# A change to a kernel

A Trainium2 kernel in Tile for eight cores. Each change is traced through the code before it is run; then its result is given, and at the end why.

## The inputs

From the reference program:

~~~python
kernel_name = 'mk_seq_postln_d1_jaxref_r4_4009cc'
~~~

The reference program's inputs, by name, type and shape, before any split over the cores:

~~~text
L0_attn_x: bfloat16 [2, 4096, 256]
L0_attn_sin: bfloat16 [1024, 16]
L0_attn_cos: bfloat16 [1024, 16]
L0_attn_decay: bfloat16 [16, 2, 1]
L0_attn_Wq: bfloat16 [256, 256]
L0_attn_Wv: bfloat16 [256, 256]
L0_attn_Wo: bfloat16 [256, 256]
L0_attn_Wg: bfloat16 [256, 256]
L0_attn_ln_g: bfloat16 [256]
L0_attn_ln_b: bfloat16 [256]
L0_ffn_gate_W: bfloat16 [256, 8]
L0_ffn_W1: bfloat16 [8, 256, 512]
L0_ffn_b1: bfloat16 [8, 512]
L0_ffn_W2: bfloat16 [8, 512, 256]
L0_ffn_b2: bfloat16 [8, 256]
~~~

## The kernel

This version passes the check below.

~~~python
import itertools
import numpy as np
import ml_dtypes
import concourse.bass as bass
import concourse.libnrt as libnrt
import concourse.replica_groups as rgroups
from concourse import mybir
F = mybir.dt.float32
B = mybir.dt.bfloat16
I32 = mybir.dt.int32
U32 = mybir.dt.uint32
ACT = mybir.ActivationFunctionType
ALU = mybir.AluOpType
AX = mybir.AxisListType
C = 56
CP = 64
CH = [2, 2, 2, 2]
EPS = 1e-5
_A = [("id", 128), ("hm", 32), ("bit", 7), ("one", 1), ("e8", 8)]
_B = [("dg", 128), ("off", 128), ("tri", 128), ("io", 64), ("id2", 128)]
def _offsets(spec):
    o, n = {}, 0
    for k, w in spec:
        o[k] = slice(n, n + w)
        n += w
    return o, n
def _tables():
    p = np.arange(128)
    v = {
        "id": np.eye(128),
        "hm": np.stack([(j * 8 + p // 16)[:, None] == np.arange(16)[None] for j in range(2)], 1).reshape(128, 32),
        "bit": np.stack([((127 - p) >> b) & 1 for b in range(7)], 1),
        "one": np.full((128, 1), 1.0 / 256),
        "e8": np.tile(np.arange(8), (128, 1)),
        "dg": np.eye(128) - 1.0 / 256,
        "off": np.full((128, 128), -1.0 / 256),
        "tri": p[:, None] < p[None, :],
        "io": np.tile(np.where(np.arange(64) < C, np.arange(64) + 1, 300), (128, 1)),
        "id2": 2 * np.eye(128),
    }
    return [np.concatenate([np.asarray(v[k], np.float32) for k, _ in s], 1).astype(ml_dtypes.bfloat16) for s in (_A, _B)]
def _carry_masks():
    m = np.zeros((8, 128, 3, 8), np.float32)
    for r in range(8):
        for k in range(3):
            s = r % 4 - 1 - k
            if s >= 0:
                m[r, :, k, (r // 4) * 4 + s] = 1.0
    return m.reshape(8, 128 * 24)
def _phys(arm, r):
    return libnrt.logical_to_physical_core_id(arm.logical - arm.logical % 8 + r, arm.node_id_4)
def _mask(arm, s, r):
    return rgroups.get_dma_mask_from_physical(_phys(arm, s), _phys(arm, r))
def input_shard_spec():
    return {"L0_attn_x": ("core_a", ("core_b", "hbm"), None)}
def kernel(tc, ins, outs):
    nc = tc.nc
    V, S, G, T = nc.vector, nc.scalar, nc.gpsimd, nc.tensor
    x = ins["L0_attn_x"]
    out = outs[0]
    pid = nc.gpsimd.partition_id()
    ta, tb = _tables()
    ca_d = nc.inline_tensor(ta)
    cb_d = nc.inline_tensor(tb)
    msk_d = nc.inline_tensor(_carry_masks())
    (oa, na), (ob_, nb_) = _offsets(_A), _offsets(_B)
    N8 = len(CH)
    with tc.sbuf_pool(name="sb", bufs=1) as sb, tc.sbuf_pool(name="wk", bufs=3) as wk, \
            tc.psum_pool(name="ps", bufs=2) as ps:
        eall = sb.tile([128, 8, 2], F, name="eall")
        every = sb.tile([128, 8, 8 * 256], B, name="every")
        xt = sb.tile([128, 8, 256], B, name="xt")
        csa = sb.tile([128, na], B, name="csa")
        csb = sb.tile([128, nb_], B, name="csb")
        K = {k: csa[:, s] for k, s in oa.items()}
        K.update({k: csb[:, s] for k, s in ob_.items()})
        dec = sb.tile([128, 32], B, name="dec")
        wr = {n: sb.tile([128, 2, 256], B, name="r" + n) for n in ("Wv", "Wq", "Wg", "Wo")}
        rows = sb.tile([36, 128], B, name="rows")
        gw = sb.tile([128, 2, 8], B, name="gw")
        b2r = sb.tile([64, 256], B, name="b2r")
        cmask = sb.tile([128, 3, 8], F, name="cmask")
        W1 = sb.tile([128, 8, 2, 512], B, name="W1")
        W2 = sb.tile([128, 8, 4, 256], B, name="W2")
        def wload(eng, n):
            eng.dma_start(wr[n][:], ins["L0_attn_" + n][:].rearrange("(k p) d -> p k d", p=128))
        nc.sync.dma_start(dec[:], ins["L0_attn_decay"][:].rearrange("h a b -> (h a b)").unsqueeze(0).to_broadcast([128, 32]))
        nc.scalar.dma_start(csa[:], ca_d[:])
        nc.sync.dma_start(xt[:, 0:4], x[0, 0:512, :].rearrange("(b p) d -> p b d", p=128))
        nc.scalar.dma_start(xt[:, 4:8], x[0, 512:1024, :].rearrange("(b p) d -> p b d", p=128))
        wload(nc.sync, "Wv")
        wload(nc.scalar, "Wq")
        wload(nc.sync, "Wg")
        nc.scalar.dma_start(csb[:], cb_d[:])
        wload(nc.sync, "Wo")
        nc.sync.dma_start(rows[0:32], ins["L0_ffn_b1"][:].rearrange("e (c p) -> (e c) p", p=128))
        nc.sync.dma_start(rows[32:34], ins["L0_attn_ln_g"][:].rearrange("(c p) -> c p", p=128))
        nc.sync.dma_start(rows[34:36], ins["L0_attn_ln_b"][:].rearrange("(c p) -> c p", p=128))
        nc.sync.dma_start(gw[:], ins["L0_ffn_gate_W"][:].rearrange("(k p) e -> p k e", p=128))
        ident = K["id"]
        E = mybir.EngineType
        sbt = lambda n, shp, dt=F: sb.tile(shp, dt, name=n)
        mh, warm, wz = sbt("mh", [128, 1]), sbt("warm", [128, 1]), sbt("wz", [128, 512], B)
        sq, fb, R, Q = sbt("sq", [128, 10, 16]), sbt("fb", [128, 7, 16]), sbt("R", [128, 4, 16]), sbt("Q", [128, 8, 16])
        Pb, zb = sbt("Pb", [128, 8, 16], B), sbt("zb", [128, 2, 16], B)
        lamc, lk, tmp16, eloc = sbt("lamc", [128, 2]), sbt("lk", [128, 2]), sbt("tmp16", [128, 2, 16]), sbt("eloc", [128, 2])
        tl, tk = sbt("tl", [128, 2, 16]), sbt("tk", [128, 2, 16])
        coef, cols, gb, nb1 = sbt("coef", [128, 2, 8]), sbt("cols", [128, 36]), sbt("gb", [128, 4]), sbt("nb1", [128, 32])
        WoG, WoB, Ig = (sbt(n, [128, 2, 264], B) for n in ("WoG", "WoB", "Ig"))
        ones, gsn, e8 = sbt("ones", [128, 128], B), sbt("gsn", [128, 8]), sbt("e8", [128, 8])
        xT = sbt("xT", [128, 2, 1024], B)
        wT = {n: sbt("t" + n, [128, 2, 256], B) for n in ("Wv", "Wq", "Wg")}
        most = sbt("most", [128, 1])
        mall = sbt("mall", [128, 8, 1])
        every2 = nc.dram_tensor("every2", [N8, 8, 128, 512], B)
        one1, cnt = sbt("one1", [128, 1], B), sbt("cnt", [1, 64])
        st = sbt("st", [128, 2, 1024])
        carry = sbt("carry", [128, 2])
        hTs = [sbt("hT%d" % i, [128, 4, 2, CP], B) for i in range(8)]
        hm = K["hm"].rearrange("p (j h) -> p j h", j=2)
        bits = K["bit"].unsqueeze(2).to_broadcast([128, 7, 16])
        lam0 = dec[:].rearrange("p (h a) -> p h a", a=2)[:, :, 1]
        def bank(tag, shp, dt=F):
            return ps.tile(shp, dt, name=tag, bufs=3 if tag == "fa" else 1 if tag == "po" else 2)
        def rsq(o, v, shp):
            V.tensor_scalar(o, v, EPS, None, ALU.add)
            G.tensor_tensor(o, o, mh[:].to_broadcast(shp), ALU.pow)
        def cp(eng, dst, src):
            if eng is S:
                S.copy(dst, src)
            else:
                eng.tensor_copy(dst, src)
        def transposes(dst, srcs, eng, tag):
            p = bank(tag, [128, 4, 128], B)
            for i, s_ in enumerate(srcs):
                T.transpose(p[:, i], s_, ident)
            cp(eng, dst, p[:, 0:len(srcs)])
        def wtrans(n, eng, tag):
            transposes(wT[n][:].rearrange("p k (c q) -> p k c q", q=128).rearrange("p k c q -> p (k c) q"),
                       [wr[n][:, c, k * 128:k * 128 + 128] for k in range(2) for c in range(2)], eng, tag)
        def transposes2(b0, eng, tag):
            p = bank(tag, [128, 2, 2, 128], B)
            for k in range(2):
                for b in range(2):
                    T.transpose(p[:, k, b], xt[:, b0 + b, k * 128:k * 128 + 128], ident)
            cp(eng, xT[:, :, b0 * 128:b0 * 128 + 256], p[:].rearrange("p k b q -> p k (b q)"))
        with tc.collective(replica_groups=[list(range(8))], shared_outs=[eall[:], every[:], mall[:], every2[:]], sems=8) as cc:
          with tc.manual_schedule(engines={E.PE, E.DVE, E.Activation, E.Pool, E.SP}):
            V.memset(wz[:], 0.0)
            G.memset(warm[:], 0.0)
            S.activation(warm[:], warm[:], ACT.Tanh)
            pw = bank("ph", [128, 512])
            for _ in range(8):
                T.matmul(pw[:], wz[:, 0:128], wz[:], start=True, stop=True)
            G.memset(b2r[:], 0.0)
            G.dma_start(cmask[:].rearrange("p a b -> p (a b)"), msk_d[bass.ds(pid, 1), :].rearrange("o (p c) -> (o p) c", p=128))
            for b in range(2):
                nc.sync.dma_start(b2r[b * 32:b * 32 + 8], ins["L0_ffn_b2"][:])
            G.memset(mh[:], -0.5)
            G.memset(ones[:], -1.0)
            G.memset(one1[:], 1.0)
            G.memset(most[:], 0.0)
            G.memset(Ig[:], 0.0)
            for h in hTs:
                G.memset(h[:, :, :, C:], 0.0)
            V.tensor_tensor(sq[:, 1], lam0, lam0, ALU.mult)
            V.tensor_copy(sq[:, 0], lam0)
            V.memset(Q[:, 7], 1.0)
            for b in range(1, 4):
                V.tensor_tensor(sq[:, b + 1], sq[:, b], sq[:, b], ALU.mult)
            V.scalar_tensor_tensor(fb[:, 0:4], sq[:, 0:4], 1.0, bits[:, 0:4], ALU.subtract, ALU.mult)
            V.tensor_tensor(sq[:, 5], sq[:, 4], sq[:, 4], ALU.mult)
            V.tensor_scalar(fb[:, 0:4], fb[:, 0:4], 1.0, None, ALU.add)
            V.tensor_tensor(sq[:, 6], sq[:, 5], sq[:, 5], ALU.mult)
            V.tensor_tensor(R[:, 0:2], fb[:, 0:2], fb[:, 2:4], ALU.mult)
            V.tensor_tensor(sq[:, 7], sq[:, 6], sq[:, 6], ALU.mult)
            V.scalar_tensor_tensor(fb[:, 4:7], sq[:, 4:7], 1.0, bits[:, 4:7], ALU.subtract, ALU.mult)
            V.tensor_tensor(sq[:, 8], sq[:, 7], sq[:, 7], ALU.mult)
            V.tensor_copy(Q[:, 6], sq[:, 7])
            V.tensor_scalar(fb[:, 4:7], fb[:, 4:7], 1.0, None, ALU.add)
            V.tensor_tensor(sq[:, 9], sq[:, 8], sq[:, 8], ALU.mult)
            V.tensor_tensor(Q[:, 4:6], Q[:, 6:8], sq[:, 8].unsqueeze(1).to_broadcast([128, 2, 16]), ALU.mult)
            V.tensor_tensor(R[:, 0:2], R[:, 0:2], fb[:, 4:6], ALU.mult)
            V.tensor_tensor(R[:, 2], R[:, 0], fb[:, 6], ALU.mult)
            V.tensor_tensor(Q[:, 0:4], Q[:, 4:8], sq[:, 9].unsqueeze(1).to_broadcast([128, 4, 16]), ALU.mult)
            V.tensor_tensor(R[:, 3], R[:, 1], R[:, 2], ALU.mult)
            V.tensor_tensor(tl[:], hm, sq[:, 0].unsqueeze(1).to_broadcast([128, 2, 16]), ALU.mult)
            V.tensor_tensor(Pb[:], Q[:], R[:, 3].unsqueeze(1).to_broadcast([128, 8, 16]), ALU.mult)
            transposes2(0, S, "py")
            wtrans("Wv", S, "ph")
            zp = bank("fa", [128, 2, 16])
            for k in range(2):
                for j in range(8):
                    T.matmul(zp[:, k], xt[:, j, k * 128:k * 128 + 128], Pb[:, j], start=j == 0, stop=j == 7)
            V.tensor_copy(zb[:], zp[:])
            wtrans("Wq", S, "py")
            ep = bank("fa", [128, 2, 16])
            for j in range(2):
                for k in range(2):
                    T.matmul(ep[:, j], wT["Wv"][:, k, j * 128:j * 128 + 128], zb[:, k], start=k == 0, stop=k == 1)
            V.tensor_tensor(tmp16[:], ep[:], hm, ALU.mult)
            V.tensor_reduce(eloc[:], tmp16[:], AX.X, ALU.add)
            inc = cc.remote_dma_broadcast_einops(eall[:], eloc[:], remote_sem=cc.sems[0], repeat="R p f -> S p R f")
            cc.wait_inc(cc.sems[0], inc, acquire=[eall[:]])
            wtrans("Wg", S, "ph")
            pc = bank("py", [128, 4, 128], B)
            T.transpose(pc[:, 0, 0:36], rows[:], ident[0:36, 0:36])
            po = bank("ph", [128, 4, 128], B)
            for k in range(2):
                for c in range(2):
                    T.transpose(po[:, k * 2 + c], wr["Wo"][:, c, k * 128:k * 128 + 128], ident)
            V.tensor_reduce(lamc[:], tl[:], AX.X, ALU.add)
            V.tensor_tensor(tk[:], hm, sq[:, 9].unsqueeze(1).to_broadcast([128, 2, 16]), ALU.mult)
            V.tensor_copy(cols[:], pc[:, 0, 0:36])
            V.tensor_reduce(lk[:], tk[:], AX.X, ALU.add)
            V.tensor_scalar(gb[:], cols[:, 32:36], 0.5, None, ALU.mult)
            V.tensor_tensor(lk[:], lk[:], lk[:], ALU.mult)
            for j in range(2):
                V.scalar_tensor_tensor(coef[:, j], cmask[:, 2], lk[:, j:j + 1], cmask[:, 1], ALU.mult, ALU.add)
            for j in range(2):
                V.scalar_tensor_tensor(coef[:, j], coef[:, j], lk[:, j:j + 1], cmask[:, 0], ALU.mult, ALU.add)
            pg = bank("py", [128, 2, 8])
            for k in range(2):
                for c in range(2):
                    T.matmul(pg[:, k], wr["Wo"][:, c, k * 128:k * 128 + 128], gw[:, c], start=c == 0, stop=c == 1)
            def fold(w, o):
                for k in range(2):
                    sc = gb[:, o + k:o + k + 1]
                    S.activation(w[:, k, 0:256], po[:, 2 * k:2 * k + 2].rearrange("p a b -> p (a b)"), ACT.Copy, scale=sc)
                    S.activation(w[:, k, 256:264], pg[:, k], ACT.Copy, scale=sc)
            for k in range(2):
                G.tensor_copy(Ig[:, k, k * 128:k * 128 + 128], ident)
                G.tensor_copy(Ig[:, k, 256:264], gw[:, k])
            G.tensor_scalar(nb1[:], cols[:, 0:32], -1.0, None, ALU.mult)
            G.tensor_copy(e8[:], K["e8"])
            for e, h in enumerate(hTs):
                G.tensor_copy(h[:, :, :, C], cols[:, e * 4:e * 4 + 4].unsqueeze(2).to_broadcast([128, 4, 2]))
            D = [dict() for _ in CH]
            first = [sum(CH[:i]) for i in range(N8)]
            def recv_carry():
                ct = sb.tile([128, 2, 8], F, name="ct")
                V.tensor_tensor(ct[:], eall[:].rearrange("p r j -> p j r"), coef[:], ALU.mult)
                V.tensor_reduce(carry[:], ct[:], AX.X, ALU.add)
                V.tensor_copy(W1[:, 0, 0, 0:2], eall[:, 0])
                for e in range(0, 8, 2):
                    for k in range(2):
                        nc.sync.dma_start(W1[:, e:e + 2, k], ins["L0_ffn_W1"][e:e + 2, k * 128:k * 128 + 128, :].rearrange("e p h -> p e h"))
                    nc.sync.dma_start(W2[:, e:e + 2], ins["L0_ffn_W2"][e:e + 2].rearrange("e (c p) d -> p e c d", p=128))
            def pre(ci):
                d = D[ci]
                NB, b0 = CH[ci], first[ci]
                n = NB * 128
                ts = slice(b0 * 128, b0 * 128 + n)
                tg = ("fa", "ph", "py", "fa")[ci]
                if ci:
                    transposes2(b0, S, tg)
                    yield
                pgt = bank(tg, [128, 2, n])
                for j in range(2):
                    for k in range(2):
                        T.matmul(pgt[:, j], wT["Wg"][:, k, j * 128:j * 128 + 128], xT[:, k, ts], start=k == 0, stop=k == 1)
                g2 = sb.tile([128, 2, n], B, name="g2_%d" % ci)
                th = wk.tile([128, 2, n], B, name="th", bufs=2)
                S.activation(th[:], pgt[:], ACT.Tanh, scale=0.5)
                d["g2"] = g2
                d["cx"] = cx = sb.tile([128, NB, 264], F, name="cx_%d" % ci)
                yield
                V.scalar_tensor_tensor(g2[:], th[:], 1.0, pgt[:], ALU.add, ALU.mult)
                yield
                for b in range(NB):
                    pb = bank(tg, [128, 264])
                    for j in range(2):
                        T.matmul(pb[:], xT[:, j, (b0 + b) * 128:(b0 + b) * 128 + 128], Ig[:, j], start=j == 0, stop=False)
                    for j in range(2):
                        T.matmul(pb[:], g2[:, j, b * 128:b * 128 + 128], WoB[:, j], start=False, stop=j == 1)
                    S.copy(cx[:, b], pb[:])
                    yield
            def front(ci):
                d = D[ci]
                NB, b0 = CH[ci], first[ci]
                n = NB * 128
                ts = slice(b0 * 128, b0 * 128 + n)
                g2, cx = d["g2"], d["cx"]
                def proj(w):
                    p = ps.tile([128, 2, n], F, name="fa", bufs=3)
                    for j in range(2):
                        for k in range(2):
                            T.matmul(p[:, j], wT[w][:, k, j * 128:j * 128 + 128], xT[:, k, ts], start=k == 0, stop=k == 1)
                    return p
                y = wk.tile([128, 2, n], B, name="y", bufs=2)
                z1 = wk.tile([128, 2, n], B, name="z1", bufs=2)
                sy = wk.tile([128, 2, n], B, name="sy", bufs=2)
                pv = proj("Wv")
                for j in range(2):
                    ini = carry[:, j:j + 1] if ci == 0 else st[:, j, b0 * 128 - 1:b0 * 128]
                    V.tensor_tensor_scan(st[:, j, ts], lamc[:, j:j + 1].to_broadcast([128, n]), pv[:, j], ini, ALU.mult, ALU.add)
                yield
                pq = proj("Wq")
                V.tensor_tensor(y[:], pq[:], st[:, :, ts], ALU.mult)
                yield
                pcn = ps.tile([128, 2, n], F, name="fa", bufs=3)
                for j in range(2):
                    for k in range(2):
                        T.matmul(pcn[:, j], K["dg"] if k == j else K["off"], y[:, k], start=k == 0, stop=k == 1)
                S.activation(sy[:], pcn[:], ACT.Square)
                V.tensor_tensor(z1[:], pcn[:], g2[:], ALU.mult)
                yield
                pst = ps.tile([128, NB], F, name="fa", bufs=3)
                for b in range(NB):
                    for j in range(2):
                        T.matmul(pst[:, b:b + 1], sy[:, j, b * 128:b * 128 + 128], K["one"], start=j == 0, stop=j == 1)
                ry = wk.tile([128, NB], F, name="ry")
                rsq(ry[:], pst[:], [128, NB])
                pas = []
                for b in range(NB):
                    pa = ps.tile([128, 264], F, name="fa", bufs=3)
                    for j in range(2):
                        T.matmul(pa[:], z1[:, j, b * 128:b * 128 + 128], WoG[:, j], start=j == 0, stop=j == 1)
                    pas.append(pa)
                yield
                r = wk.tile([128, NB, 264], F, name="r", bufs=2)
                mv = wk.tile([128, NB, 2], F, name="mv")
                lg = wk.tile([128, NB, 8], F, name="lg")
                bst = wk.tile([128, NB, V.BN_STATS_DIM], F, name="bst")
                for b in range(NB):
                    V.scalar_tensor_tensor(r[:, b], pas[b][:], ry[:, b:b + 1], cx[:, b], ALU.mult, ALU.add)
                for b in range(NB):
                    V.bn_stats(bst[:, b], r[:, b, 0:256])
                for b in range(NB):
                    V.bn_aggr(mv[:, b], bst[:, b])
                for b in range(NB):
                    V.scalar_tensor_tensor(lg[:, b], gsn[:], mv[:, b, 0:1], r[:, b, 256:264], ALU.mult, ALU.add)
                r1 = wk.tile([128, NB], F, name="r1")
                rsq(r1[:], mv[:, :, 1], [128, NB])
                m8 = wk.tile([128, NB, 8], F, name="m8")
                i8 = wk.tile([128, NB, 8], U32, name="i8")
                for b in range(NB):
                    V.max(m8[:, b], lg[:, b])
                for b in range(NB):
                    V.max_index(i8[:, b], m8[:, b], lg[:, b])
                ix = wk.tile([128, NB, 2], F, name="ix")
                V.tensor_copy(ix[:], i8[:, :, 0:2])
                M = wk.tile([128, NB, 2, 8], F, name="M")
                V.tensor_tensor(M[:], e8[:].unsqueeze(1).unsqueeze(1).to_broadcast([128, NB, 2, 8]),
                                ix[:].unsqueeze(3).to_broadcast([128, NB, 2, 8]), ALU.is_equal)
                mk = wk.tile([128, NB, 8], B, name="mk")
                V.tensor_tensor(mk[:], M[:, :, 0], M[:, :, 1], ALU.add)
                yield
                prk2 = ps.tile([128, 2, NB, 8], F, name="fa", bufs=3)
                prk = prk2[:, 0]
                T.matmul(prk.rearrange("p a b -> p (a b)"), K["tri"], mk[:].rearrange("p a b -> p (a b)"), start=True, stop=True)
                T.matmul(prk2[0:1, 1].rearrange("p a b -> p (a b)"), one1[:], mk[:].rearrange("p a b -> p (a b)"), start=True, stop=True)
                rkb = wk.tile([128, NB, 8], B, name="rkb")
                V.scalar_tensor_tensor(rkb[:], prk, 1.0, mk[:], ALU.add, ALU.mult)
                S.copy(cnt[:, b0 * 8:(b0 + NB) * 8], prk2[0:1, 1].rearrange("p a b -> p (a b)"))
                nm = wk.tile([128, NB], F, name="nm")
                V.scalar_tensor_tensor(nm[:], mv[:, :, 0], -1.0, r1[:], ALU.mult, ALU.mult)
                x1 = wk.tile([128, NB, 256], B, name="x1", bufs=4)
                for b in range(NB):
                    S.activation(x1[:, b], r[:, b, 0:256], ACT.Identity, bias=nm[:, b:b + 1], scale=r1[:, b:b + 1])
                io = K["io"].unsqueeze(1).to_broadcast([128, 8, CP])
                Sds = []
                for b in range(NB):
                    Sd = wk.tile([128, 8, CP], B, name="Sd")
                    V.tensor_tensor(Sd[:], io, rkb[:, b].unsqueeze(2).to_broadcast([128, 8, CP]), ALU.is_equal)
                    Sds.append(Sd)
                Sw = wk.tile([128, NB, 8, CP], B, name="Sw", bufs=4)
                XS = [wk.tile([128, 8, NB, C], B, name="XS%d" % k) for k in range(2)]
                ST = wk.tile([128, NB, 4, 128], B, name="ST", bufs=4)
                d.update(x1=x1, XS=XS, ST=ST)
                yield
                for b in range(NB):
                    Sd = Sds[b]
                    for k in range(2):
                        px = ps.tile([128, 8, C], F, name="fa", bufs=3)
                        T.matmul(px[:], x1[:, b, k * 128:k * 128 + 128], Sd[:, :, 0:C], start=True, stop=True)
                        cp(S if k else V, XS[k][:, :, b], px[:])
                    yield
                bc8 = lambda a: a.unsqueeze(2).to_broadcast([128, NB, 8])
                d8 = wk.tile([128, NB, 8], F, name="d8")
                V.tensor_tensor(d8[:], m8[:], m8[:, :, 0:1].to_broadcast([128, NB, 8]), ALU.subtract)
                V.tensor_tensor(d8[:], d8[:], bc8(r1[:]), ALU.mult)
                ex = wk.tile([128, NB, 8], F, name="ex")
                S.activation(ex[:], d8[:], ACT.Exp)
                Z = wk.tile([128, NB], F, name="Z")
                V.tensor_reduce(Z[:], ex[:], AX.X, ALU.add)
                den = wk.tile([128, NB], F, name="den")
                V.scalar_tensor_tensor(den[:], Z[:], 1e-8, ex[:, :, 0], ALU.mult, ALU.add)
                V.tensor_tensor(den[:], den[:], ex[:, :, 1], ALU.add)
                V.reciprocal(den[:], den[:])
                w12 = wk.tile([128, NB, 2], F, name="w12")
                V.tensor_tensor(w12[:], ex[:, :, 0:2], den[:].unsqueeze(2).to_broadcast([128, NB, 2]), ALU.mult)
                V.tensor_tensor(M[:], M[:], w12[:].unsqueeze(3).to_broadcast([128, NB, 2, 8]), ALU.mult)
                cw = wk.tile([128, NB, 8], F, name="cw")
                V.tensor_tensor(cw[:], M[:, :, 0], M[:, :, 1], ALU.add)
                for b in range(NB):
                    G.tensor_tensor(Sw[:, b], Sds[b][:], cw[:, b].unsqueeze(2).to_broadcast([128, 8, CP]), ALU.mult)
                G.tensor_copy(Sw[:, :, :, C], cw[:])
                cwb = wk.tile([128, NB, 32], B, name="cwb", bufs=4)
                G.memset(cwb[:], 0.0)
                G.tensor_copy(cwb[:, :, 0:8], cw[:])
                co = wk.tile([128, NB, 8], B, name="co", bufs=4)
                G.tensor_scalar(co[:], rkb[:], float(C), None, ALU.is_gt)
                G.tensor_tensor(co[:], co[:], cw[:], ALU.mult)
                d.update(Sw=Sw, cwb=cwb, co=co)
                yield
            def scatter(ci):
                d, NB = D[ci], CH[ci]
                ST, Sw, cwb = d["ST"], d["Sw"], d["cwb"]
                for b in range(NB):
                    transposes(ST[:, b], [Sw[:, b, 2 * q:2 * q + 2].rearrange("p a b -> p (a b)") for q in range(4)], S, "fa")
                    yield
                pct = ps.tile([32 * NB, 128], B, name="fa", bufs=3)
                T.transpose(pct[:], cwb[:].rearrange("p a b -> p (a b)"), ident)
                d["cwT"] = wk.tile([32 * NB, 128], B, name="cwT", bufs=4)
                S.copy(d["cwT"][:], pct[:])
                yield
            def first_layer(ci, e):
                d, NB = D[ci], CH[ci]
                if e == 0:
                    d["ye"] = wk.tile([128, 4, NB, 256], B, name="ye", bufs=4)
                w = NB * C
                ph = ps.tile([128, 4, w], F, name="ph")
                for c in range(4):
                    for k in range(2):
                        T.matmul(ph[:, c], W1[:, e, k, c * 128:c * 128 + 128], d["XS"][k][:, e].rearrange("p a b -> p (a b)"), start=k == 0, stop=k == 1)
                V.tensor_tensor(hTs[e][:, :, 0:NB, 0:C], ph[:].rearrange("p c (b s) -> p c b s", s=C),
                                nb1[:, e * 4:e * 4 + 4].unsqueeze(2).unsqueeze(3).to_broadcast([128, 4, NB, C]), ALU.max)
            def second_layer(ci, q, blocks, eng):
                d = D[ci]
                n = len(blocks)
                py = ps.tile([128, n, 256], F, name="py")
                for b in blocks:
                    for c in range(4):
                        for i in range(2):
                            T.matmul(py[i * 64:i * 64 + 64, b - blocks[0]], hTs[2 * q + i][:, c, b], W2[:, 2 * q + i, c], start=c == 0, stop=c == 3)
                cp(eng, d["ye"][:, q, blocks[0]:blocks[0] + n], py[:])
            def combine(ci, blocks, tag, dst=None):
                d = D[ci]
                n, g0 = len(blocks), first[ci] + blocks[0]
                last = n < CH[ci]
                if dst is not None:
                    ob = dst
                elif ci < 2:
                    ob = wk.tile([128, n, 256], B, name="ob")[:]
                    d["ob"] = ob
                else:
                    ob = every[:, 0, g0 * 256:(g0 + n) * 256].rearrange("p (b d) -> p b d", d=256)
                mv2 = wk.tile([128, n, 2], F, name="mv2")
                po2 = bank(tag, [128, n, 256])
                for k, b in enumerate(blocks):
                    T.matmul(po2[:, k], K["id2"], d["x1"][:, b], start=True, stop=False)
                    T.matmul(po2[:, k], d["cwT"][b * 32:b * 32 + 32], b2r[b * 32:b * 32 + 32], start=False, stop=False)
                    for q in range(4):
                        T.matmul(po2[:, k], d["ST"][:, b, q], d["ye"][:, q, b], start=False, stop=q == 3)
                    bst = wk.tile([128, V.BN_STATS_DIM], F, name="bst2")
                    V.bn_stats(bst[:], po2[:, k])
                    V.bn_aggr(mv2[:, k], bst[:])
                    yield
                r2 = wk.tile([128, n], F, name="r2")
                rsq(r2[:], mv2[:, :, 1], [128, n])
                yield
                if last:
                    V.tensor_scalar(ob[:, 0, :], po2[:, 0], mv2[:, 0, 0:1], r2[:, 0:1], ALU.subtract, ALU.mult)
                else:
                    nm2 = wk.tile([128, n], F, name="nm2")
                    V.scalar_tensor_tensor(nm2[:], mv2[:, :, 0], -1.0, r2[:], ALU.mult, ALU.mult)
                    for k in range(n):
                        S.activation(ob[:, k, :], po2[:, k], ACT.Identity, bias=nm2[:, k:k + 1], scale=r2[:, k:k + 1])
                yield
            def store(g0, n):
                for a_ in range(2):
                    dst = out[a_].rearrange("(r b p) d -> p r b d", r=4, p=128)
                    src = every[:, a_ * 4:a_ * 4 + 4].rearrange("p r (b d) -> p r b d", d=256)
                    for b in range(g0, g0 + n):
                        nc.sync.dma_start(dst[:, :, b], src[:, :, b])
            sems = iter(cc.sems[1:])
            def send(ci, blocks):
                d = D[ci]
                n, g0 = len(blocks), first[ci] + blocks[0]
                cs = slice(g0 * 256, (g0 + n) * 256)
                sem = next(sems)
                if ci < 2:
                    inc = cc.remote_dma_broadcast_einops(every[:, :, cs], d["ob"].rearrange("p a b -> p (a b)"), remote_sem=sem, repeat="R p f -> S p R f")
                    cc.wait_inc(sem, inc, acquire=[every[:, :, cs]])
                    store(g0, n)
                    return
                for arm in tc.SwitchCoreId([E.Pool, E.SP], n=128):
                    rk_ = arm.logical % 8
                    if rk_:
                        a = libnrt.CoreAddress.from_physical(_phys(arm, 0))
                        cc.remote_dma(every[:, rk_, cs], every[:, 0, cs], remote_sem=sem,
                                      pid=a.pnc, routing_id=a.rid, dma_engine_mask=_mask(arm, rk_, 0))
                    else:
                        cc.wait_entry_barrier(synchronizes=[])
                        tot = sum(bin(_mask(arm, s, 0)).count("1") for s in range(1, 8))
                        cc.wait_inc(sem, tot, acquire=[every[:, :, cs]])
                        store(g0, n)
            def tell():
                V.tensor_reduce(most[0:1], cnt[:], AX.X, ALU.max)
                sem = next(sems)
                inc = cc.remote_dma_broadcast_einops(mall[:], most[:], remote_sem=sem, repeat="R p f -> S p R f")
                cc.wait_inc(sem, inc, acquire=[mall[:]])
                full = sbt("full", [1, 1], I32)
                V.tensor_reduce(full[:], mall[0:1].rearrange("p r f -> p (r f)"), AX.X, ALU.max)
                return full
            def spill(cis):
                one = lambda nm, shp, dt=B: wk.tile(shp, dt, name=nm, bufs=1)
                xo, coT, row, ho, aT = (one(nm, [128, n_, 4, 128]) for nm, n_ in (("xo", 2), ("coT", 1), ("row", 1), ("ho", 4), ("aT", 2)))
                pair = [(D[ci], b) for ci in cis for b in range(CH[ci])]
                px = [bank("py", [128, 4, 128], B) for _ in range(2)]
                pc_ = bank("ph", [128, 4, 128], B)
                for n_, (d, b) in enumerate(pair):
                    for k in range(2):
                        T.transpose(px[k][:, n_], d["x1"][:, b, k * 128:k * 128 + 128], ident)
                    T.transpose(pc_[0:8, n_], d["co"][:, b], ident)
                for k in range(2):
                    V.tensor_copy(xo[:, k], px[k][:])
                V.tensor_copy(coT[0:8, 0], pc_[0:8])
                acc = [bank("fa", [128, 4, 128]) for _ in range(2)]
                for e in range(8):
                    pw_ = bank("fa", [128, 4, 128])
                    T.matmul(pw_[:], ident[0:8, e:e + 1].to_broadcast([8, 128]), coT[0:8, 0], start=True, stop=True)
                    V.tensor_copy(row[:, 0], pw_[:])
                    for c in range(4):
                        ph_ = bank("ph", [128, 4, 128])
                        for k in range(2):
                            T.matmul(ph_[:], W1[:, e, k, c * 128:c * 128 + 128], xo[:, k], start=k == 0, stop=k == 1)
                        V.scalar_tensor_tensor(ho[:, c], ph_[:], nb1[:, e * 4 + c:e * 4 + c + 1], row[:, 0], ALU.max, ALU.mult)
                    for c in range(4):
                        for k in range(2):
                            T.matmul(acc[k][:], W2[:, e, c, k * 128:k * 128 + 128], ho[:, c], start=e == 0 and c == 0, stop=e == 7 and c == 3)
                for k in range(2):
                    V.tensor_copy(aT[:, k], acc[k][:])
                for n_, (d, b) in enumerate(pair):
                    pb_ = bank("py", [128, 2, 128], B)
                    for k in range(2):
                        T.transpose(pb_[:, k], aT[:, k, n_], ident)
                    x1b = d["x1"][:, b]
                    V.scalar_tensor_tensor(x1b, pb_[:].rearrange("p a b -> p (a b)"), 0.5, x1b, ALU.mult, ALU.add)
            def step(g, n=1):
                for _ in range(n):
                    if next(g, g) is g:
                        return False
                return True
            def drain(g):
                while step(g):
                    pass
            pres = [pre(i) for i in range(N8)]
            fronts = [front(i) for i in range(N8)]
            step(pres[0])
            fold(WoB, 2)
            fold(WoG, 0)
            pe = bank("py", [128, 8])
            for k in range(2):
                T.matmul(pe[:], ones[:], gw[:, k], start=k == 0, stop=k == 1)
            V.tensor_copy(gsn[:], pe[:])
            recv_carry()
            step(fronts[0])
            step(fronts[0])
            step(pres[0])
            step(pres[1])
            step(pres[1])
            step(fronts[0])
            step(pres[0], 2)
            step(fronts[0])
            step(pres[1], 2)
            step(pres[2], 2)
            step(fronts[0])
            step(pres[1])
            step(fronts[0])
            step(fronts[0], 2)
            step(fronts[0])
          if True:
            drain(fronts[0])
            scat = [scatter(i) for i in range(N8)]
            both = [0, 1]
            todo = []
            lag = None
            fill = itertools.chain(pres[1], fronts[1], pres[2], scat[0], fronts[2], pres[3], scat[1], fronts[3], scat[2], scat[3])
            def work():
                if todo:
                    if isinstance(todo[0], tuple):
                        send(*todo.pop(0))
                    elif not step(todo[0]):
                        todo.pop(0)
                        work()
            for ci in range(N8):
                drain(pres[ci])
                drain(fronts[ci])
                for q in range(4):
                    for i in range(2):
                        first_layer(ci, 2 * q + i)
                        step(fill, 3)
                        if ci == N8 - 1:
                            work()
                    if lag:
                        second_layer(*lag, both if lag[0] < N8 - 1 else [0], S)
                        if lag[1] == 3:
                            drain(scat[lag[0]])
                            todo += [combine(lag[0], both, "po"), (lag[0], both)]
                    lag = (ci, q)
                    step(fill, 3)
                    work()
            for t in todo:
                send(*t) if isinstance(t, tuple) else drain(t)
            z = N8 - 1
            full = tell()
            second_layer(z, 3, [0], S)
            drain(scat[z])
            c0, c1 = combine(z, [0], "fa"), combine(z, [1], "fa")
            for q in range(4):
                second_layer(z, q, [1], V if q % 2 else S)
                step(c0)
            send(z, [0])
            drain(c1)
            send(z, [1])
            full = nc.values_load(full[:], min_val=0, max_val=128)
            with tc.If(full > C, preferred_fallthrough_block=True):
                spill([0, 1])
                spill([2, 3])
                sem, inc = next(sems), 0
                for ci in range(N8):
                    ob = wk.tile([128, 2, 256], B, name="ob")
                    drain(combine(ci, both, "po", ob[:]))
                    inc += cc.remote_dma_broadcast_einops(every2[ci], ob[:].rearrange("p a b -> p (a b)"), remote_sem=sem, repeat="R p f -> S R p f")
                cc.wait_inc(sem, inc, acquire=[every2[:]])
                for ci in range(N8):
                    for r_ in range(8):
                        t0 = (r_ % 4) * 1024 + ci * 256
                        nc.sync.dma_start(out[r_ // 4, t0:t0 + 256, :].rearrange("(b p) d -> p b d", p=128), every2[ci, r_].rearrange("p (b d) -> p b d", d=256))
~~~

## The check

Each version is built for the chip and then run in the instruction-level simulator with its race detector on. The run must end, and the outputs must be finite and agree with the reference within bounds. A version can fail by a data race, a semaphore race, a deadlock, NaN or inf, wrong values, a read of memory that it has not written, or a refusal by the build. The simulator fills memory that was never written with NaN and refuses most reads of bytes that still belong to an earlier tile. Tile gives a tile its slot at its first write; tiles of one tag take their slots in the order in which the code first writes them, while other ready work may be reordered; a deadlock over slots is found when the kernel is built. The race detector takes semaphore waits and drains, with what follows from them, as order. Queue order serves between TensorE's matmuls and transposes, except in the row-tile case below; on another engine it does not order a compute instruction's write after an earlier compute instruction's read, whatever the distance. It also counts as data races, when nothing orders them, two engines on one PSUM bank and 32-partition quadrant, reads included; two matmuls from different row tiles of one tiling mode into one bank and quadrant; and two Pool instructions in which different Q7 cores both read or both write the same 16 partitions, the cores being counted from each operand's start partition. A wait on an engine's compute instruction covers its earlier compute instructions. Most reads of SBUF or PSUM bytes last written under another tensor's name are refused, padding included.

## Change 1, to the kernel above

~~~diff
--- before.py
+++ after.py
@@ -121,7 +121,7 @@
         bits = K["bit"].unsqueeze(2).to_broadcast([128, 7, 16])
         lam0 = dec[:].rearrange("p (h a) -> p h a", a=2)[:, :, 1]
         def bank(tag, shp, dt=F):
-            return ps.tile(shp, dt, name=tag, bufs=3 if tag == "fa" else 1 if tag == "po" else 2)
+            return ps.tile(shp, dt, name=tag, bufs=1 if tag in ("po", "fb") else 2)
         def rsq(o, v, shp):
             V.tensor_scalar(o, v, EPS, None, ALU.add)
             G.tensor_tensor(o, o, mh[:].to_broadcast(shp), ALU.pow)
@@ -268,7 +268,7 @@
                 V.scalar_tensor_tensor(g2[:], th[:], 1.0, pgt[:], ALU.add, ALU.mult)
                 yield
                 for b in range(NB):
-                    pb = bank(tg, [128, 264])
+                    pb = bank("fa" if ci > 1 else tg, [128, 264])
                     for j in range(2):
                         T.matmul(pb[:], xT[:, j, (b0 + b) * 128:(b0 + b) * 128 + 128], Ig[:, j], start=j == 0, stop=False)
                     for j in range(2):
@@ -282,7 +282,7 @@
                 ts = slice(b0 * 128, b0 * 128 + n)
                 g2, cx = d["g2"], d["cx"]
                 def proj(w):
-                    p = ps.tile([128, 2, n], F, name="fa", bufs=3)
+                    p = ps.tile([128, 2, n], F, name="fa", bufs=2)
                     for j in range(2):
                         for k in range(2):
                             T.matmul(p[:, j], wT[w][:, k, j * 128:j * 128 + 128], xT[:, k, ts], start=k == 0, stop=k == 1)
@@ -298,14 +298,14 @@
                 pq = proj("Wq")
                 V.tensor_tensor(y[:], pq[:], st[:, :, ts], ALU.mult)
                 yield
-                pcn = ps.tile([128, 2, n], F, name="fa", bufs=3)
+                pcn = ps.tile([128, 2, n], F, name="fa", bufs=2)
                 for j in range(2):
                     for k in range(2):
                         T.matmul(pcn[:, j], K["dg"] if k == j else K["off"], y[:, k], start=k == 0, stop=k == 1)
                 S.activation(sy[:], pcn[:], ACT.Square)
                 V.tensor_tensor(z1[:], pcn[:], g2[:], ALU.mult)
                 yield
-                pst = ps.tile([128, NB], F, name="fa", bufs=3)
+                pst = ps.tile([128, NB], F, name="fa", bufs=2)
                 for b in range(NB):
                     for j in range(2):
                         T.matmul(pst[:, b:b + 1], sy[:, j, b * 128:b * 128 + 128], K["one"], start=j == 0, stop=j == 1)
@@ -313,12 +313,12 @@
                 rsq(ry[:], pst[:], [128, NB])
                 pas = []
                 for b in range(NB):
-                    pa = ps.tile([128, 264], F, name="fa", bufs=3)
+                    pa = ps.tile([128, 264], F, name="fa", bufs=2)
                     for j in range(2):
                         T.matmul(pa[:], z1[:, j, b * 128:b * 128 + 128], WoG[:, j], start=j == 0, stop=j == 1)
                     pas.append(pa)
                 yield
-                r = wk.tile([128, NB, 264], F, name="r", bufs=2)
+                r = wk.tile([128, NB, 264], F, name="r", bufs=3)
                 mv = wk.tile([128, NB, 2], F, name="mv")
                 lg = wk.tile([128, NB, 8], F, name="lg")
                 bst = wk.tile([128, NB, V.BN_STATS_DIM], F, name="bst")
@@ -332,6 +332,7 @@
                     V.scalar_tensor_tensor(lg[:, b], gsn[:], mv[:, b, 0:1], r[:, b, 256:264], ALU.mult, ALU.add)
                 r1 = wk.tile([128, NB], F, name="r1")
                 rsq(r1[:], mv[:, :, 1], [128, NB])
+                yield
                 m8 = wk.tile([128, NB, 8], F, name="m8")
                 i8 = wk.tile([128, NB, 8], U32, name="i8")
                 for b in range(NB):
@@ -346,7 +347,7 @@
                 mk = wk.tile([128, NB, 8], B, name="mk")
                 V.tensor_tensor(mk[:], M[:, :, 0], M[:, :, 1], ALU.add)
                 yield
-                prk2 = ps.tile([128, 2, NB, 8], F, name="fa", bufs=3)
+                prk2 = bank("fb", [128, 2, NB, 8])
                 prk = prk2[:, 0]
                 T.matmul(prk.rearrange("p a b -> p (a b)"), K["tri"], mk[:].rearrange("p a b -> p (a b)"), start=True, stop=True)
                 T.matmul(prk2[0:1, 1].rearrange("p a b -> p (a b)"), one1[:], mk[:].rearrange("p a b -> p (a b)"), start=True, stop=True)
@@ -372,7 +373,7 @@
                 for b in range(NB):
                     Sd = Sds[b]
                     for k in range(2):
-                        px = ps.tile([128, 8, C], F, name="fa", bufs=3)
+                        px = bank("fb" if ci else ("ph", "py", "fa", "fb")[2 * b + k], [128, 8, C])
                         T.matmul(px[:], x1[:, b, k * 128:k * 128 + 128], Sd[:, :, 0:C], start=True, stop=True)
                         cp(S if k else V, XS[k][:, :, b], px[:])
                     yield
@@ -408,9 +409,9 @@
                 d, NB = D[ci], CH[ci]
                 ST, Sw, cwb = d["ST"], d["Sw"], d["cwb"]
                 for b in range(NB):
-                    transposes(ST[:, b], [Sw[:, b, 2 * q:2 * q + 2].rearrange("p a b -> p (a b)") for q in range(4)], S, "fa")
+                    transposes(ST[:, b], [Sw[:, b, 2 * q:2 * q + 2].rearrange("p a b -> p (a b)") for q in range(4)], S, "fb")
                     yield
-                pct = ps.tile([32 * NB, 128], B, name="fa", bufs=3)
+                pct = bank("fb", [32 * NB, 128], B)
                 T.transpose(pct[:], cwb[:].rearrange("p a b -> p (a b)"), ident)
                 d["cwT"] = wk.tile([32 * NB, 128], B, name="cwT", bufs=4)
                 S.copy(d["cwT"][:], pct[:])
@@ -567,6 +568,7 @@
             step(pres[1], 2)
             step(pres[2], 2)
             step(fronts[0])
+            step(fronts[0])
             step(pres[1])
             step(fronts[0])
             step(fronts[0], 2)
@@ -577,7 +579,18 @@
             both = [0, 1]
             todo = []
             lag = None
-            fill = itertools.chain(pres[1], fronts[1], pres[2], scat[0], fronts[2], pres[3], scat[1], fronts[3], scat[2], scat[3])
+            def mix(*gs):
+                gs = list(gs)
+                while gs:
+                    for g in list(gs):
+                        if not step(g):
+                            gs.remove(g)
+                        else:
+                            yield
+            def early(i):
+                return itertools.islice(fronts[i], 5)
+            fill = itertools.chain(pres[1], early(1), mix(fronts[1], itertools.chain(pres[2], early(2))), scat[0],
+                                   mix(itertools.chain(fronts[2], scat[1]), itertools.chain(pres[3], early(3))), fronts[3], scat[2], scat[3])
             def work():
                 if todo:
                     if isinstance(todo[0], tuple):
~~~

### Trace

1. The hunks, in order.
- `bank`: tag "fa" falls from 3 buffers to 2, and "fb" is new with 1.
- `pre`: `pb` takes "fa" for ci of 2 or 3.
- `proj`, `pcn`, `pst`, `pa`: "fa" with bufs=2.
- `r`: bufs from 2 to 3. A `yield` is added after `rsq(r1...)`.
- `prk2`: now on "fb".
- `px`: "fb" for ci > 0, and for ci = 0 "ph", "py", "fa", "fb".
- `scatter`: the transposes and `pct` move to "fb".
- One more `step(fronts[0])` in the scheduled block.
- `mix`, `early` and a new `fill` order.

2. PSUM space. Before: fa 3 + ph 2 + py 2 + po 1 = 8 banks. After: fa 2 + ph 2 + py 2 + po 1 + fb 1 = 8. The Trainium skill's PSUM page gives 8 banks of 2 KiB per partition. `prk2` is 2·2·8·4 = 128 B, `px` is 8·56·4 = 1792 B, and `transposes` uses 4·128·2 = 1024 B, so each fits one bank. No `bufs=3` remains on "fa". The space closes. In SBUF, `r` grows by 2·264·4 = 2112 B, which is small.

3. Manual block, "fa" with two slots. `zp` and `ep` are read at once. `pgt` of pre 0 is then live until `V.scalar_tensor_tensor(g2[:], ...)`, which is issued after two steps of front 0. Does `pq` block on it? `pv` takes the other slot and is freed by the scan, which is issued before `pq`; slots come from a free pool, so `pq` follows `pv` there. DVE order is scan, `y`, `g2`, and `y` needs only `pq` and the scan's `st`. No cycle. `pcn`, then `pb` twice, each find a tile whose readers are already issued. `pst` is read by `rsq` before both `pa` are written, and the two `pa` then fill the tag until `r`.

4. Between the `pa` writes and `r` come `step(pres[1], 2)` on "ph" and `step(pres[2], 2)` on "py". Neither touches "fa" (`tg` is "ph" and "py", and pre 2 has not reached its `pb`). Front 0 then does `r`, and the added step covers the new yield. The count of steps matches: the front had nine yields and has ten, and the block calls one more.

5. `px` of front 0: "ph" and "py" for b = 0. Pre 2's `pgt` holds one "py" slot until its `g2`, and the other is free after the transposes. For b = 1, "fa" is free after `r`, and "fb" is free after `rkb` and the `cnt` copy have read `prk2`. It closes.

6. `fill`. Does a generator run before its data? `early(1)` follows `pres[1]`; `early(2)` follows `pres[2]` inside one chain; `early(3)` follows `pres[3]`. `islice(..., 5)` stops after `r1` without taking a sixth item, so `mix` resumes the same generator at `m8`. The scan of front 2 reads `st[:, j, b0 * 128 - 1:b0 * 128]`, written by front 1's first step, which lies in `early(1)`. `scat[1]` follows the mix that finishes front 1. Those orders hold, and `drain` at each ci merely takes the rest.

7. Work-pool tags under the overlap. While front 1 runs its sixth to tenth steps, front 2 can reach only its fifth. So `r`, `mv`, `lg` and `r1` have at most two fronts live against three buffers, and `Sd` (two per front, three buffers) is never shared by two overlapping fronts. In "fa", front 2's two `pa` are released by `r`, which needs `ry`, `cx` and `pas`, all earlier tiles. In "fb", `px` and `scatter` tiles each have their reader directly after them. No cycle there.

8. Among the remaining users of "fa" that no hunk edits: `combine(z, [0], "fa")` and `combine(z, [1], "fa")`, and `spill`. For the two combines, c0 is stepped through the loop over q: its matmuls need `ye` through q = 3 for block 0, which came from `second_layer` on "py". One "fa" slot each, two in all. c1 starts afterwards. It closes.

9. `spill` calls `bank("fa", ...)` twice for `acc = [bank("fa", [128, 4, 128]) for _ in range(2)]`, and once per expert for `pw_ = bank("fa", [128, 4, 128])`. Each tile is 4·128·4 = 2048 B, one bank. How many are live together, given that a slot comes at the first write?
 - e = 0: `pw_` is written first (slot a), and is read by `V.tensor_copy(row[:, 0], pw_[:])`, which frees it. The `ho` values follow through "ph". Then c = 0 writes `acc[0]` and `acc[1]` with `start=e == 0 and c == 0`; these take both slots.
 - e = 1: `pw_` is first written by `T.matmul(pw_[:], ident[0:8, e:e + 1]...)` and needs a third slot. `acc[0]` and `acc[1]` are still to be accumulated into.
 - Release of the accumulators: their last reader is `V.tensor_copy(aT[:, k], acc[k][:])`, after the loop, which needs the matmuls up to `stop=e == 7 and c == 3`.
 - Those matmuls for e = 1 read `ho`, which reads `row[:, 0]`, which is copied from the e = 1 `pw_`.
 So `pw_` waits for `acc`, and `acc` waits for `pw_`.

10. Can anything open that cycle? Reordering ready work does not help, since the dependency is through data: the e = 1 product needs `row`, and `acc` must carry all eight experts. Writing all the `pw_` ahead of `acc` is barred because tiles of one tag are first written in code order, and `row` is also one buffer. With the former three slots, `pw_` used the third and the loop closed. The expression in `bank` now gives 2 for "fa". The `tc.If(full > C, ...)` only decides at run time whether the block executes; its instructions are still scheduled and given slots in the build, so a count below C does not avoid it.

11. Weighing. The main path, the manual block, the mixed generators and the eight-bank total all hold. The forecast rests on `spill`: two live accumulators plus a per-expert `pw_` on a tag of two buffers, a slot cycle from e = 1 on every schedule, found when the kernel is built and so before any race or value could show.

Verdict before the run: it deadlocks (chance of passing: 4 in 100).

### Result

The version deadlocked.

~~~text
concourse.bass_interp.DeadlockException: Deadlock detected!
Tile fa_2384 (needed by I-2385, InstMatmult from kernel.py::524) is waiting for a slot of tag 'fa' (without tag= or offset=, a tile's tag is its name) of pool 'ps' (bufs=2); all of that tag's slots are held by fa_2355, fa_2356.
Tile ph_2395 (needed by I-2396, InstMatmult from kernel.py::529) is waiting for a slot of tag 'ph' (without tag= or offset=, a tile's tag is its name) of pool 'ps' (bufs=2); all of that tag's slots are held by ph_2387, ph_2391.
If the tiles on a line above must be live at the same time, raise bufs= for their tag or give some of them another tag.
Core 0, ins I-2386, InstTensorCopy from kernel.py::525 deadlocked waiting for instruction I-2385, InstMatmult from kernel.py::524 to complete in instruction I-2386
Core 0, ins I-2390, InstTensorScalarPtr from kernel.py::530 deadlocked waiting for instruction I-2386, InstTensorCopy from kernel.py::525 to complete in instruction I-2390
Core 0, ins I-2394, InstTensorScalarPtr from kernel.py::530 deadlocked waiting for instruction I-2386, InstTensorCopy from kernel.py::525 to complete in instruction I-2394
Core 0, ins I-2397, InstMatmult from kernel.py::529 deadlocked waiting for instruction I-2396, InstMatmult from kernel.py::529 to start in instruction I-2397
Core 0, ins I-2398, InstTensorScalarPtr from kernel.py::530 deadlocked waiting for instruction I-2397, InstMatmult from kernel.py::529 to complete in instruction I-2398
Core 0, ins I-2400, InstMatmult from kernel.py::529 deadlocked waiting for instruction I-2396, InstMatmult from kernel.py::529 to start in instruction I-2400
Core 0, ins I-2402, InstTensorScalarPtr from kernel.py::530 deadlocke
~~~

## Trying a fix

Step 9 found it. The message's fa_2384, needed by I-2385, is the `pw_` of e = 1; fa_2355 and fa_2356 are `acc`. The stalled "ph" tile ph_2395 follows from I-2386, the copy into `row`. `pw_` needs another tag, and "fb" has a free bank.

~~~diff
--- before.py
+++ after.py
@@ -521,5 +521,5 @@
                 acc = [bank("fa", [128, 4, 128]) for _ in range(2)]
                 for e in range(8):
-                    pw_ = bank("fa", [128, 4, 128])
+                    pw_ = bank("fb", [128, 4, 128])
                     T.matmul(pw_[:], ident[0:8, e:e + 1].to_broadcast([8, 128]), coT[0:8, 0], start=True, stop=True)
                     V.tensor_copy(row[:, 0], pw_[:])
~~~

`acc` keeps both "fa" slots, and each `pw_` takes the one "fb" slot and is released by its copy into `row`, which waits for no later tile. Its 2048 B fill exactly one bank, so the total stays at 8. Earlier "fb" tiles are all read before `spill`. The remaining risk is a race or wrong value in the mixed order, which the build's stop hid. Chance of passing: 88 in 100.

The patched version passed the check.

The run confirms that the check's build and simulation now pass with `pw_` on "fb"; the patched version was not run on a chip. The patch cures the fault for the check, since the cycle over slots is gone. It gives up no part of the change: "fa" stays at two buffers, and in `spill` each `pw_` still has one slot, as the third "fa" buffer gave it. No other place needs mending.

## Why change 1 failed

The rule is the check's: a tile gets its slot at its first write, and waits while all slots of its tag are held by tiles with uses still to come. Tiles that need each other's progress must therefore fit their tag together. Before the change, the third "fa" buffer protected `spill`, one more than its two accumulators hold across the loop.

On a chip. The build stops while the instructions are being ordered, so no program exists and nothing reaches a chip.

The trace in hindsight. The forecast was right. Steps 9 and 10 decided it, and both hold. The recount agrees: 4·128·4 = 2048 B a tile, and banks 2 + 2 + 2 + 1 + 1 = 8. The result bears out step 10's claim that code under `tc.If(full > C, ...)` takes slots in the build whatever the count is at run time. It says nothing directly of races or values in the front and mix interleaving of steps 3 to 8, but the patched version keeps those lines and passed.

To carry over. When a change lowers the buffers of a pool tag, count the tiles live together for every user of that tag, including code under a runtime `If` and accumulators that stay open across a loop which keeps writing new tiles of the same tag.
